# A change to a kernel

A Trainium2 kernel in raw Bass. Each change is traced through the code before it is run; then its result is given, and at the end why.

## The inputs

From the reference program:

~~~python
kernel_name = 'mk_conv_preact_d4_conv_nhwc768_r4_ed9d26'
~~~

The reference program's inputs, by name, type and shape:

~~~text
x: float32 [2, 48, 48, 192]
L0_conv_registers: float32 [16, 192]
L0_conv_qkv_w: float32 [576, 192]
L0_conv_qkv_b: float32 [576]
L0_conv_out_w: float32 [192, 192]
L0_conv_out_b: float32 [192]
L1_conv_in_proj_w: float32 [192, 192]
L1_conv_conv_w: float32 [96, 1, 3, 3]
L1_conv_conv_b: float32 [96]
L1_conv_x_proj_w: float32 [4, 44, 96]
L1_conv_dt_projs_w: float32 [4, 96, 12]
L1_conv_dt_projs_b: float32 [4, 96]
L1_conv_A_logs: float32 [384, 16]
L1_conv_Ds: float32 [384]
L1_conv_out_norm_g: float32 [96]
L1_conv_out_norm_b: float32 [96]
L1_conv_out_proj_w: float32 [192, 96]
L2_conv_in_proj_w: float32 [192, 192]
L2_conv_conv_w: float32 [96, 1, 3, 3]
L2_conv_conv_b: float32 [96]
L2_conv_x_proj_w: float32 [4, 44, 96]
L2_conv_dt_projs_w: float32 [4, 96, 12]
L2_conv_dt_projs_b: float32 [4, 96]
L2_conv_A_logs: float32 [384, 16]
L2_conv_Ds: float32 [384]
L2_conv_out_norm_g: float32 [96]
L2_conv_out_norm_b: float32 [96]
L2_conv_out_proj_w: float32 [192, 96]
L3_conv_qkv_w: float32 [192, 576]
L3_conv_qkv_b: float32 [576]
L3_conv_proj_w: float32 [192, 192]
L3_conv_proj_b: float32 [192]
L3_conv_rel_pos_h: float32 [31, 16]
L3_conv_rel_pos_w: float32 [31, 16]
~~~

## The kernel

This version passes the check below. Parts that the changes do not touch are left out, as marked.

~~~python
from contextlib import ExitStack
import numpy as np
import concourse.bass as bass
from concourse import mybir
F32 = mybir.dt.float32
F16 = mybir.dt.float16
BF16 = mybir.dt.bfloat16
ALU = mybir.AluOpType
ACT = mybir.ActivationFunctionType
AX_X = mybir.AxisListType.X
B, H, W, C = 2, 48, 48, 192
L = H * W
TOK = B * L
CP, CC = 96, 2
# ... lines 15 to 19 left out
CH = 512
LCH = [(s, min(CH, L - s)) for s in range(0, L, CH)]
# ... lines 22 to 31 left out
DI, NS, DT_R, ND = 96, 16, 12, 4
# ... lines 33 to 40 left out
A_MOST, DT_LEAST = 2.0 ** 115, 2.0 ** -109
class Chain:
    def __init__(self, eng, sem, base=0):
        self.eng, self.sem, self.base, self.n = eng, sem, base, 0
    def __call__(self, ins):
        self.n += 1
        ins.then_inc(self.sem, 1)
        self.eng.wait_ge(self.sem, self.base + self.n)
class Scope:
    def __init__(self, nc, name):
        self.nc, self.name, self.stack, self.sems = nc, name, ExitStack(), []
# ... lines 52 to 58 left out
    def sb(self, name, shape, dtype=F32):
        return self.stack.enter_context(self.nc.sbuf_tensor(f"{self.name}_{name}", shape, dtype))
    def ps(self, name, shape, dtype=F32):
        return self.stack.enter_context(self.nc.psum_tensor(f"{self.name}_{name}", shape, dtype))
    def sem(self, name):
        self.sems.append(self.nc.alloc_semaphore(f"{self.name}_{name}"))
        return self.sems[-1]
    def block(self):
        return self.nc.Block()
def group_norm(nc, name, X, XN, group_mean, load=None):
# ... lines 69 to 79 left out
        loaded = s.sem("loaded")
# ... lines 81 to 84 left out
        parts = [(c, b) for c in range(CC) for b in range(B)]
# ... lines 86 to 88 left out
                def _(sp):
                    load(sp, loaded)
# ... lines 91 to 123 left out
            def _(pe):
                pe.wait_ge(channel_ready, 1)
                pe.matmul(gm_ps[:, 0:CC * B], group_mean[:, :], mv[:, :, 0], start=True, stop=True)\
                  .then_inc(gm_ready, 1)
                pe.wait_ge(spread_ready, 1)
                pe.matmul(gv_ps[:, 0:CC * B], group_mean[:, :], spread[:], start=True, stop=True)\
                  .then_inc(gv_ready, 1)
            @block.scalar
            def _(act):
                act.wait_ge(var_ready, 1)
                act.activation(sd[:], sd[:], ACT.Sqrt).then_inc(sd_ready, 1)
                act.wait_ge(affine_ready, 1)
                for n, (c, b) in enumerate(parts):
                    if n % 2 == 0:
                        act.activation(XN[:, c, b * L:(b + 1) * L], X[:, c, b * L:(b + 1) * L],
                                       ACT.Identity, scale=rstd[:, n:n + 1], bias=shift[:, n:n + 1])\
                           .then_inc(xn_act, 1)
                act.wait_ge(xn_act, 2)
# ... lines 142 to 146 left out
        loaded, ready, added, stored = (s.sem(n) for n in ("loaded", "ready", "added", "stored"))
# ... lines 148 to 179 left out
            def _(dve):
                for n, (m, at, w) in enumerate(jobs):
                    dve.wait_ge(ready, n + 1)
                    x = X[:, m, at:at + w]
                    if bias_dram is not None:
                        dve.scalar_tensor_tensor(x, acc[n % 4][:, 0:w], b_sb[:, m:m + 1], x,
                                                 ALU.add, ALU.add).then_inc(added, 1)
                    else:
                        dve.tensor_tensor(x, acc[n % 4][:, 0:w], x, ALU.add).then_inc(added, 1)
                dve.wait_ge(added, len(jobs))
def qk_projection(nc, name, XN, wT, bias_dram, homes, regs=None, q_keep=None, early=(),
                  patches=False, copies=2):
# ... lines 192 to 198 left out
        hi = s.sb("hi", [CP, 2, LK], F16)
        lo = s.sb("lo", [CP, 2, LK], F16)
        acc = [s.ps(f"acc{i}", [CP, CH]) for i in range(4)]
        loaded, ready, valued, rounded, split = (
            s.sem(n) for n in ("loaded", "ready", "valued", "rounded", "split"))
        stored = [s.sem(f"stored{i}") for i in range(2)]
# ... lines 205 to 275 left out
            def _(act):
                for n, (slot, q, c, b, at, w, _) in enumerate(jobs):
                    act.wait_ge(valued, n + 1)
                    if slot >= 2:
                        act.wait_ge(stored[slot % 2], 16 * copies * (slot // 2))
                    act.activation(stored_order(n, hi[:, slot % 2, at:at + w]), home(n, value(n)), ACT.Copy)\
                       .then_inc(rounded, 1)
def v_projection(nc, name, XN, wT, bias_dram, V, regs=None):
    with Scope(nc, name) as s:
        w_sb = s.sb("w", [CP, CC, C])
        bias = s.sb("bias", [128, C])
        r_sb = s.sb("r", [CP, CC, NREG])
        acc = [s.ps(f"acc{i}", [128, CH]) for i in range(4)]
        loaded, ready, done = s.sem("loaded"), s.sem("ready"), s.sem("done")
# ... lines 290 to 293 left out
            def _(sp):
                sp.dma_start(w_sb[:], wT.rearrange("(k p) n -> p k n", p=CP)[:, :, 2 * C:3 * C]).then_inc(loaded, 16)
                sp.dma_start(bias[:], bias_dram[2 * C:3 * C].rearrange("(a n) -> a n", a=1).to_broadcast([128, C]))\
                  .then_inc(loaded, 16)
                if regs is not None:
                    sp.dma_start(r_sb[:], regs.rearrange("(k p) n -> p k n", p=CP)).then_inc(loaded, 16)
                sp.wait_ge(loaded, n_loads)
            @block.tensor
            def _(pe):
                pe.wait_ge(loaded, n_loads)
                for n, (tile, rows) in enumerate(jobs):
                    if n >= 4:
                        pe.wait_ge(done, n - 3)
                    for k in range(CC):
                        src = XN[:, k, tile * 128:(tile + 1) * 128] if rows == 128 else r_sb[:, k, :]
                        mm = pe.matmul(acc[n % 4][0:rows, 0:C], src, w_sb[:, k, :], start=k == 0, stop=k == CC - 1)
                    mm.then_inc(ready, 1)
            @block.vector
            def _(dve):
                dve.wait_ge(loaded, n_loads)
                for n, (tile, rows) in enumerate(jobs):
                    dve.wait_ge(ready, n + 1)
                    dve.tensor_tensor(V[0:rows, tile, :, 0:HD], acc[n % 4][0:rows, 0:C].rearrange("p (h d) -> p h d", d=HD),
                                      bias[0:rows, :].rearrange("p (h d) -> p h d", d=HD), ALU.add)\
                       .then_inc(done, 1)
                dve.wait_ge(done, len(jobs))
# ... lines 320 to 327 left out
def layer0_attention(nc, parts_dram, V, mask_d, eye_bf_d, eye, o_dram, sum_dram):
    HPB = 4
    UP = NPT
    U = 2 * UP
# ... lines 332 to 337 left out
    LEAD = U
    JB = NH // HPB
    LOADS, STORES = 6 * 16, 8 * 16
    with Scope(nc, "l0a") as s:
# ... lines 342 to 353 left out
        consts, ones_set, cleared = s.sem("consts"), s.sem("ones_set"), s.sem("cleared")
        loaded = [s.sem(f"loaded{i}") for i in range(HPB)]
        v_ready = [s.sem(f"v_ready{i}") for i in range(HPB)]
        stored = [s.sem(f"stored{i}") for i in range(2)]
        scored, maxed, exped, evac_dve, evac_act, summed, o_taken = (
            s.sem(n) for n in ("scored", "maxed", "exped", "evac_dve", "evac_act", "summed", "o_taken"))
        turned = [s.sem(f"turned{x}") for x in range(2)]
        def lead(eng, *sems):
            for x in sems:
                eng.sem_inc(x, LEAD)
        def unit(u):
            pair, v = divmod(u, UP)
            return 2 * pair + v % 2, 2 * (v // 2)
# ... lines 367 to 369 left out
        with s.block() as block:
# ... lines 371 to 493 left out
            def _(act):
                lead(act, exped, evac_act)
                def exps(i, u):
# ... lines 497 to 499 left out
                    for x in range(2):
                        last = act.activation(P[:, u % 2, x, :], s_ps[u % 2][:, x, 0:WKR], ACT.Exp,
                                              bias=nmax[:, u % 2, x:x + 1])
                    last.then_inc(exped, 1)
                def take(i, u):
                    act.wait_ge(turned[1], i * U + u + 1 + LEAD)
                    act.wait_ge(summed, i * NQ + u // 2 - 1 + LEAD)
                    evacuate(lambda o, p: act.activation(o, p, ACT.Copy), u, 1).then_inc(evac_act, 1)
                with act.Fori(0, B * JB) as i:
                    for u in range(U + 1):
                        if u < U:
# ... lines 511 to 517 stand in the diff
    with Scope(nc, name) as s:
        w_sb = s.sb("w", [CP, CC, 2 * DI])
# ... lines 520 to 524 left out
        conv = s.sb("conv", [DI, B, L])
        e = s.sb("e", [DI, B, L])
        x_ps = [s.ps(f"x{i}", [DI, CH]) for i in range(3)]
        z_ps = [s.ps(f"zp{i}", [DI, CH]) for i in range(3)]
        c_ps = [s.ps(f"c{i}", [DI, CH]) for i in range(2)]
        loaded, padded, x_ready, placed, z_ready, z_moved, diag_made, taps_summed = (
# ... lines 531 to 536 stand in the diff
        strips = [(b, r) for b in range(B) for r in range(0, H, PH)]
# ... lines 538 to 540 left out
        UNIT = 2 * PH
# ... lines 542 to 544 left out
        with s.block() as block:
            @block.sync
            def _(sp):
                sp.dma_start(w_sb[:], t[pre + "in_wT"].rearrange("(k p) n -> p k n", p=CP)).then_inc(loaded, 16)
                sp.dma_start(cw[:], t[pre + "conv_w"]).then_inc(loaded, 16)
                sp.dma_start(cb[:], t[pre + "conv_b"]).then_inc(loaded, 16)
                for n, (b, r) in enumerate(strips):
# ... lines 552 to 559 stand in the diff
                def project(n, half, out, done):
                    b, r = strips[n]
                    at = b * L + r * W
                    for k in range(CC):
                        mm = pe.matmul(out[:, 0:STRIP], w_sb[:, k, half * DI:(half + 1) * DI],
                                       XN[:, k, at:at + STRIP], start=k == 0, stop=k == CC - 1)
                    mm.then_inc(done, 1)
# ... lines 567 to 571 left out
                for j, (b, r) in enumerate(PE_STRIPS):
# ... lines 573 to 579 left out
                    for k in range(9):
                        mm = pe.matmul(c_ps[j % 2][:, 0:STRIP].rearrange("p (h w) -> p h w", w=W), diag[:, k, :],
# ... lines 582 to 585 left out
            def _(pool):
                pool.memset(pad[:], 0.0).then_inc(padded, 1)
# ... lines 588 to 621 left out
            def _(dve):
# ... lines 623 to 627 left out
                for b, r in DVE_UNITS:
                    dve.wait_ge(placed, placed_for(b, r + UNIT))
                    c = image_of(conv[:, b, :])[:, r:r + UNIT, :]
                    for k in range(9):
                        src = pad[:, b, r + k // 3:r + k // 3 + UNIT, k % 3:k % 3 + W]
                        if k == 0:
                            link(dve.tensor_scalar(c, src, cw[:, 0:1], cb[:, 0:1], ALU.mult, ALU.add))
                        else:
                            link(dve.scalar_tensor_tensor(c, src, cw[:, k:k + 1], c, ALU.mult, ALU.add))
                    dve.sem_inc(tapped, 1)
                for b in range(B):
                    dve.wait_ge(exped, b + 1)
                    dve.tensor_scalar(e[:, b, :], e[:, b, :], 1.0, E_MOST, ALU.add, ALU.min).then_inc(raised, 1)
                for b in range(B):
# ... lines 642 to 850 stand in the diff
    TC = 768
# ... lines 852 to 860 left out
    with Scope(nc, name) as s:
        PICK = s.sb("pick", [DI, NG, 128], BF16)
        SUM = s.sb("sum", [128, NG, 32])
        EYE = s.sb("eye", [DI, DI])
        A = s.sb("a", [128, ND * NN])
# ... lines 866 to 872 left out
        S = s.sb("s", [128, NN, TC])
# ... lines 874 to 879 left out
        consts = s.sem("consts")
        loaded = [s.sem(f"loaded{i}") for i in range(2)]
        rep_loaded = [s.sem(f"rep_loaded{i}") for i in range(2)]
        a_capped, a_exped, a_turned = s.sem("a_capped"), s.sem("a_exped"), s.sem("a_turned")
        du_made, dt_made, exped, multiplied, du_copied, pool_multiplied = (
            s.sem(n) for n in ("du_made", "dt_made", "exped", "multiplied", "du_copied", "pool_multiplied"))
# ... lines 886 to 905 left out
        with s.block() as block:
# ... lines 907 to 1058 left out
            def _(pool):
# ... lines 1060 to 1069 left out
                for st in range(STEPS):
                    k, p, d, c, n = place(st)
                    pool.wait_ge(scanned, st + 1)
                    if st >= NSC:
                        pool.wait_ge(piece_summed, ((st - NSC) // NT + 1) * NT)
# ... lines 1075 to 1095 stand in the diff
        z_loaded = [s.sem(f"z_loaded{b}") for b in range(B)]
        consts, centre_made = s.sem("consts"), s.sem("centre_made")
        centred, kept, squared, varied, logged, rooted, scaled, done = (
            s.sem(n) for n in ("centred", "kept", "squared", "varied", "logged", "rooted", "scaled", "done"))
# ... lines 1100 to 1104 left out
        def piece(buf, n):
            b, at = jobs[n]
            return buf[:, b, at:at + STRIP]
        with s.block() as block:
            @block.sync
# ... lines 1110 to 1123 stand in the diff
                        pe.wait_ge(logged, n - 3)
                    pe.matmul(var_ps[n % 4][:, 0:STRIP], ones_mean[:], piece(y, n), start=True, stop=True)\
                      .then_inc(varied, 1)
                for n in range(NJ + LAG):
                    if n < NJ:
# ... lines 1129 to 1131 left out
                        if n >= 4:
                            pe.wait_ge(kept, n - 3)
# ... lines 1134 to 1140 stand in the diff
                        take_variance(n - LAG)
            @block.scalar
            def _(act):
                for b in range(B):
                    act.wait_ge(z_loaded[b], 16)
                    act.activation(e[:, b, :], z[:, b, :], ACT.Exp, scale=-1.0).then_inc(zexped, 1)
# ... lines 1147 to 1153 stand in the diff
                        act.activation(piece(y, n), piece(yc, n), ACT.Square).then_inc(squared, 1)
                    if n >= LAG:
                        act.wait_ge(varied, n - LAG + 1)
                        act.activation(piece(y, n - LAG), var_ps[(n - LAG) % 4][:, 0:STRIP], ACT.Ln, bias=eps[:, 0:1])\
                           .then_inc(logged, 1)
                for b in range(B):
                    act.wait_ge(zlogged, b + 1)
                    act.activation(e[:, b, :], e[:, b, :], ACT.Exp, scale=-1.0).then_inc(zsigmoid, 1)
                for n in range(NJ):
                    act.wait_ge(logged, n + 1)
                    act.activation(piece(y, n), piece(y, n), ACT.Exp, scale=-0.5).then_inc(rooted, 1)
            @block.vector
            def _(dve):
                def finish(n):
                    b, at = jobs[n]
                    dve.wait_ge(scaled, n + 1)
                    dve.wait_ge(zgated, b + 1)
                    dve.scalar_tensor_tensor(YG[:, 0, b * L + at:b * L + at + STRIP], piece(yc, n), bb[:, 0:1], piece(z, n),
# ... lines 1172 to 1178 stand in the diff
                for n in range(NJ):
                    dve.wait_ge(centred, n + 1)
                    dve.tensor_copy(piece(yc, n), acc[n % 4][:, 0:STRIP]).then_inc(kept, 1)
# ... lines 1182 to 1196 left out
    LEAD = 16
# ... lines 1198 to 1200 left out
        hi = [s.sb(f"hi{i}", [CP, B, L], F16) for i in range(2)]
        lo = [s.sb(f"lo{i}", [CP, B, L], F16) for i in range(2)]
        acc = [s.ps(f"acc{i}", [CP, CH]) for i in range(4)]
        loaded, relative, cleared, ready, rounded, split = (
            s.sem(n) for n in ("loaded", "relative", "cleared", "ready", "rounded", "split"))
        stored = [s.sem(f"stored{i}") for i in range(2)]
        rows = [(grp, kind) for grp in range(2) for kind in range(2)]
        NR = len(rows)
        STORES = 16 * 2 * B
# ... lines 1210 to 1212 left out
        def lead(eng, *sems):
            for x in sems:
                eng.sem_inc(x, LEAD)
# ... lines 1216 to 1248 left out
            def _(pool):
                for x in (hi, lo):
                    for b in range(B):
                        pool.memset(image(x[0], b)[:, RW:H, :], 0.0).then_inc(cleared, 1)
                        pool.memset(image(x[1], b)[:, :, RW:W], 0.0).then_inc(cleared, 1)
# ... lines 1254 to 1282 left out
            def _(dve):
                lead(dve, split)
                dve.wait_ge(loaded, 32)
                dve.tensor_tensor(table[:], table[:], last[:], ALU.subtract).then_inc(relative, 1)
                dve.wait_ge(cleared, 4 * B)
                for c in range(CC):
                    for n, (r, g) in enumerate(jobs):
                        dve.wait_ge(rounded, c * J + n + 1 + LEAD)
                        dve.tensor_tensor(home(n, lo), banked(n), home(n, hi), ALU.subtract).then_inc(split, 1)
def layer3_attention(nc, t, qx_dram, kx_dram, hx_dram, V, eye, o_dram, sum_dram, inv_dram):
    LEAD = 160
# ... lines 1294 to 1296 left out
    NQC = len(LCH)
# ... lines 1298 to 1302 left out
    VAR = RK // 8
# ... lines 1304 to 1309 left out
    NP = 5
    LOADS, SHIFTS, STORES = 16 * (2 * VAR + 1), 16 * VAR, 16 * NQC
    with Scope(nc, "l3a") as s:
        Q = [s.sb(f"q{i}", [KROWS, VAR, L], F16) for i in range(HPB)]
        K = [s.sb(f"k{i}", [KROWS, L], F16) for i in range(HPB)]
        VH = [s.sb(f"vh{i}", [128, KT, ONE]) for i in range(HPB)]
# ... lines 1316 to 1329 left out
        consts, cleared = s.sem("consts"), s.sem("cleared")
        loaded = [s.sem(f"loaded{i}") for i in range(HPB)]
# ... lines 1332 to 1336 left out
        scored, exped, summed, o_taken, mx_made, mx_taken, m_made = (
            s.sem(n) for n in ("scored", "exped", "summed", "o_taken", "mx_made", "mx_taken", "m_made"))
# ... lines 1339 to 1364 left out
        for pos, what in enumerate(ring):
# ... lines 1366 to 1380 left out
        def lead(eng, *sems):
            for x in sems:
                eng.sem_inc(x, START.get(x, LEAD))
# ... lines 1384 to 1628 left out
        loaded = [s.sem(f"loaded{i}") for i in range(len(rows))]
# ... lines 1630 to 1662 left out
def build(nc, t, out):
    with ExitStack() as outer:
        g = Scope(nc, "g")
        outer.enter_context(g)
        X = g.sb("x", [CP, CC, TOK])
        group_mean = g.sb("group_mean", [CP, CP])
        eye = g.sb("eye", [128, 128])
        ones_mean = g.sb("ones_mean", [DI, DI])
        def dram(name, shape, dtype):
            return nc.dram_tensor(name, shape, dtype, kind="Internal").ap()
# ... lines 1673 to 1678 left out
            sp.dma_start(eye[:], t["eye"]).then_inc(sem, 16)
            sp.dma_start(ones_mean[:], t["ones_mean"]).then_inc(sem, 16)
        load.total = 16 * (CC * B + 3)
        with Scope(nc, "l0") as s0:
# ... lines 1683 to 1729 left out
                def _(sp):
                    sp.wait_ge(v_loaded, 16 * B * NPT * (len(CUTS) + 1))
            layer0_attention(nc, parts, V, t["l0_mask"], t["eye_bf"], eye, o_dram, sum_dram)
# ... lines 1733 to 1736 left out
            out_projection(nc, "l0p", X, OT, t["l0_owT"], t["L0_conv_out_b"], CP, CC)
# ... lines 1738 to 1744 stand in the diff
            y_dram = dram(pre + "y", [B * 2 + 1, DI, L], F32)
            with Scope(nc, pre + "u") as su:
                U = su.sb("u", [DI, B, L])
                UT = su.sb("ut", [DI, B, L])
# ... lines 1749 to 1760 stand in the diff
        hx_dram = dram("l3_hx", [BH, RK, 2, L], F16)
        ox_dram = dram("l3_out", [BH + 1, HD, L], F32)
        sum_dram = dram("l3_sums", [BH + 1, L], F32)
        inv_dram = dram("l3_inverses", [BH + 1, L], F32)
# ... lines 1765 to 1768 left out
        with Scope(nc, "l3") as s3:
            V = s3.sb("v", [128, TOK // 128, NH, HD])
            with Scope(nc, "l3q") as sq:
                QF = sq.sb("qf", [CP, CC, TOK])
                with Scope(nc, "l3n") as sn:
                    XN = sn.sb("xn", [CP, CC, TOK])
# ... lines 1775 to 1796 left out
    key, row, col = np.arange(L), np.arange(L) // W, np.arange(L) % W
# ... lines 1798 to 1823 left out
def kernel(**inputs):
# ... lines 1825 to 1827 left out
    turned = lambda m: np.ascontiguousarray(m.T)
    data = {
# ... lines 1830 to 1838 left out
    for kind, n in enumerate(("rel_pos_h", "rel_pos_w")):
        for head in range(HPC):
            at = slice(head * HD, (head + 1) * HD)
            rel[0, at, kind, head // 3, TAB - RW:, head % 3] = w[n][RW - 1::-1].T
            rel[1, at, kind, head // 3, TAB - RW:, head % 3] = w[n][RW:].T
    data["l3_rel"] = rel
    for layer in (1, 2):
        w = {n[8:]: v for n, v in a.items() if n.startswith(f"L{layer}_conv_")}
        p = f"l{layer}_"
# ... lines 1848 to 1858 stand in the diff
        al = w["A_logs"].reshape(2, 2, 3, 4, 8, NS).transpose(4, 5, 1, 0, 3, 2)
        data[p + "A"] = np.ascontiguousarray(al.reshape(128, 48))
        data[p + "norm_g"] = w["out_norm_g"].reshape(DI, 1)
        data[p + "norm_b"] = w["out_norm_b"].reshape(DI, 1)
        data[p + "owT"] = turned(w["out_proj_w"])
# ... lines 1864 to 1870 left out
~~~

## The check

Each version is built for the chip and then run in the instruction-level simulator with its race detector on. The run must end, and the outputs must be finite and agree with the reference within bounds. A version can fail by a data race, a semaphore race, a deadlock, NaN or inf, wrong values, a read of memory that it has not written, or a refusal by the build. The simulator fills memory that was never written with NaN and refuses most reads of bytes that still belong to an earlier tile. The race detector takes semaphore waits and drains, with what follows from them, as order. Queue order serves between TensorE's matmuls and transposes, except in the row-tile case below; on another engine it does not order a compute instruction's write after an earlier compute instruction's read, whatever the distance. It also counts as data races, when nothing orders them, two engines on one PSUM bank and 32-partition quadrant, reads included; two matmuls from different row tiles of one tiling mode into one bank and quadrant; and two Pool instructions in which different Q7 cores both read or both write the same 16 partitions, the cores being counted from each operand's start partition. A wait on an engine's compute instruction covers its earlier compute instructions. Most reads of SBUF or PSUM bytes last written under another tensor's name are refused, padding included.

## Change 1, to the kernel above

~~~diff
--- before.py
+++ after.py
@@ -511,7 +511,7 @@
                             exps(i, u)
                         if u >= 1:
                             take(i, u - 1)
-def ssm_conv(nc, name, XN, t, pre, U, UT, z_dram, eye):
+def ssm_conv(nc, name, XN, t, pre, U, UT, z_dram, u_dram, eye):
     PADW = W + 2
     STRIP = PH * W
     E_MOST = 3e38
@@ -531,6 +531,7 @@
             s.sem(n) for n in ("loaded", "padded", "x_ready", "placed", "z_ready", "z_moved", "diag_made",
                                "taps_summed"))
         z_stored = [s.sem(f"z_stored{i}") for i in range(2)]
+        u_stored = s.sem("u_stored")
         tapped, own, strip_moved, exped, raised, logged, sigmoid, gated, turned = (
             s.sem(n) for n in ("tapped", "own", "strip_moved", "exped", "raised", "logged", "sigmoid", "gated",
                                "turned"))
@@ -552,8 +553,12 @@
                     sp.wait_ge(z_moved, n + 1)
                     at = b * L + r * W
                     sp.dma_start(z_dram[:, at:at + STRIP], z[:, n % 2, :]).then_inc(z_stored[n % 2], 16)
+                for b in range(B):
+                    sp.wait_ge(gated, b + 1)
+                    sp.dma_start(u_dram[b], U[:, b, :]).then_inc(u_stored, 16)
                 for x in z_stored:
                     sp.wait_ge(x, 16 * n_s // 2)
+                sp.wait_ge(u_stored, 16 * B)
             @block.tensor
             def _(pe):
                 pe.wait_ge(loaded, 48)
@@ -642,209 +647,193 @@
                     dve.wait_ge(sigmoid, b + 1)
                     dve.tensor_tensor(U[:, b, :], conv[:, b, :], e[:, b, :], ALU.mult).then_inc(gated, 1)
                 dve.wait_ge(gated, B)
-def ssm_prepare(nc, name, t, pre, U, UT, dt_dram, du_dram, bc_dram, skip_dram):
-    LEAD = 4
+def ssm_prepare(nc, name, t, pre, U, UT, dt_dram, du_dram, bc_dram):
+    UNITS = B * ND
+    WIDE = [(at, min(2 * CH, L - at)) for at in range(0, L, 2 * CH)]
+    NW = len(WIDE)
+    NP = 4
     with Scope(nc, name) as s:
-        wx = s.sb("wx", [DI, ND, CP])
+        wx = s.sb("wx", [DI, ND, 2 * NS])
+        wxdt = s.sb("wxdt", [DT_R, ND, DI])
         wdt = s.sb("wdt", [DT_R, ND, DI])
-        bdt = s.sb("bdt", [DI, ND])
-        Dk = s.sb("dk", [DI, ND])
-        dsum = s.sb("dsum", [DI, 1])
-        skip = s.sb("skip", [DI, L])
-        XD = s.sb("xd", [CP, 2, L])
-        T = s.sb("t", [DI, 2, L])
-        E = s.sb("e", [DI, 2, L])
-        Wb = s.sb("wb", [DI, 2, L])
-        parts = {k: s.sb(f"parts_{k}", [DI, 3, L], BF16) for k in ("t", "u")}
-        xd_ps = [s.ps(f"xd{i}", [CP, CH]) for i in range(4)]
-        dt_ps = [s.ps(f"dt{i}", [DI, CH]) for i in range(4)]
-        loaded = s.sem("loaded")
-        xd_made, xd_taken, dt_made, dt_taken = (s.sem(n) for n in ("xd_made", "xd_taken", "dt_made", "dt_taken"))
-        absed, exped, plus1, delta, logged, softed, dt_done, du_done, dt_held = (
-            s.sem(n) for n in ("absed", "exped", "plus1", "delta", "logged", "softed", "dt_done", "du_done",
-                               "dt_held"))
-        hi = {k: s.sem(f"hi_{k}") for k in parts}
-        rest = {k: s.sem(f"rest_{k}") for k in parts}
-        mid = {k: s.sem(f"mid_{k}") for k in parts}
-        low = {k: s.sem(f"low_{k}") for k in parts}
-        stored = {k: s.sem(f"stored_{k}") for k in ("x0", "x1", *parts)}
-        skipped, skip_stored, skip_own = s.sem("skipped"), s.sem("skip_stored"), s.sem("skip_own")
-        STORES = {"x0": 2 * 16, "x1": 2 * 16, "t": 16, "u": 16}
-        ROUNDS = {"x0": B * ND // 2, "x1": B * ND // 2, "t": B * ND, "u": B * ND}
-        def lead(eng, *sems):
-            for x in sems:
-                eng.sem_inc(x, LEAD)
-        def whole(k, n):
-            return {"t": T, "u": E}[k][:, n % 2, :]
-        SPLITS = ("u", "t")
-        PRODUCTS = [("xd", c) for c in range(4)] + [("dt", 0), ("xd", 4)] + [("dt", c) for c in range(1, 5)]
-        def source(k, b):
-            return (UT if k % 2 else U)[:, bass.ds(b, 1), :]
+        bias = s.sb("bias", [128, ND])
+        weights = s.sb("weights", [DI, ND, 128])
+        T = s.sb("t", [128, 3, L])
+        E = s.sb("e", [DI, 3, L])
+        Wb = s.sb("wb", [DI, L])
+        LN = s.sb("ln", [DI, L])
+        high = {w: s.sb(f"high_{w}", [DI, 2, L], BF16) for w in "tu"}
+        middle = {w: s.sb(f"middle_{w}", [DI, 2, L], BF16) for w in "tu"}
+        low = {w: s.sb(f"low_{w}", [DI, L], BF16) for w in "tu"}
+        x_ps = [s.ps(f"x{i}", [128, 2, CH]) for i in range(NP)]
+        loaded, folded, placed, made, taken = (
+            s.sem(n) for n in ("loaded", "folded", "placed", "made", "taken"))
+        absed, exped, raised, logged, joined, turned = (
+            s.sem(n) for n in ("absed", "exped", "raised", "logged", "joined", "turned"))
+        dt_done, du_done = s.sem("dt_done"), s.sem("du_done")
+        done = {"t": dt_done, "u": du_done}
+        highed, rested, middled, lowed = (
+            {w: s.sem(f"{n}_{w}") for w in "tu"} for n in ("highed", "rested", "middled", "lowed"))
+        bc_stored = [s.sem(f"bc_stored{i}") for i in range(3)]
+        high_stored = [s.sem(f"high_stored{i}") for i in range(2)]
+        middle_stored = [s.sem(f"middle_stored{i}") for i in range(2)]
+        low_stored = s.sem("low_stored")
+        def unit(n):
+            b, r = divmod(n, ND)
+            return b, (0, 2, 1, 3)[r]
+        def source(n):
+            b, k = unit(n)
+            return (UT if k % 2 else U)[:, b, :]
+        def whole(w, n):
+            return {"t": T, "u": E}[w][0:DI, n % 3, :]
         with s.block() as block:
             @block.sync
             def _(sp):
-                sp.dma_start(wx[:], t[pre + "xwT"].rearrange("k p n -> p k n")).then_inc(loaded, 16)
+                sp.dma_start(wx[:], t[pre + "xw_bc"].rearrange("k p n -> p k n")).then_inc(loaded, 16)
+                sp.dma_start(wxdt[:], t[pre + "xw_dt"].rearrange("k p n -> p k n")).then_inc(loaded, 16)
                 sp.dma_start(wdt[:], t[pre + "dtwT"].rearrange("k p n -> p k n")).then_inc(loaded, 16)
-                sp.dma_start(bdt[:], t[pre + "dtb"]).then_inc(loaded, 16)
-                sp.dma_start(Dk[:], t[pre + "D"]).then_inc(loaded, 16)
-                with sp.Fori(0, B) as b:
-                    sp.wait_ge(skipped, b + 1 + LEAD)
-                    sp.dma_start(skip_dram[bass.ds(b, 1), :, :].rearrange("a p l -> (a p) l"), skip[:])\
-                      .then_inc(skip_stored, 16)
-                    for k in range(ND):
-                        n = b * ND + k
-                        at = b * ND + (k % 2) * 2 + k // 2
-                        sp.wait_ge(xd_taken, (n + 1) * len(LCH) + LEAD)
-                        for j, row in enumerate((32, 64)):
-                            sp.dma_start(bc_dram[bass.ds(at * 2 + j, 1), :, :].rearrange("a n l -> (a n) l"),
-                                         XD[row:row + NS, k % 2, :]).then_inc(stored[f"x{k % 2}"], 16)
-                        for w, d in (("u", du_dram), ("t", dt_dram)):
-                            sp.wait_ge(low[w], n + 1 + LEAD)
-                            sp.dma_start(d[bass.ds(at, 1), :, :, :].rearrange("a c p l -> (a p) c l"), parts[w][:])\
-                              .then_inc(stored[w], 16)
-                for w in stored:
-                    sp.wait_ge(stored[w], STORES[w] * ROUNDS[w] + 1)
-                sp.wait_ge(skip_stored, 16 * B + 1)
+                sp.dma_start(bias[0:DI, :], t[pre + "dtb"]).then_inc(loaded, 16)
+                homes = {"t": dt_dram, "u": du_dram}
+                for n in range(UNITS + 2):
+                    if n < UNITS:
+                        sp.wait_ge(taken, (n + 1) * NW)
+                        sp.dma_start(bc_dram[2 * n:2 * n + 2, :, :].rearrange("a n l -> (a n) l"), T[DI:128, n % 3, :])\
+                          .then_inc(bc_stored[n % 3], 16)
+                        for w in "tu":
+                            sp.wait_ge(highed[w], n + 1)
+                            sp.dma_start(homes[w][n, 0, :, :], high[w][:, n % 2, :]).then_inc(high_stored[n % 2], 16)
+                    if 1 <= n <= UNITS:
+                        for w in "tu":
+                            sp.wait_ge(middled[w], n)
+                            sp.dma_start(homes[w][n - 1, 1, :, :], middle[w][:, (n - 1) % 2, :])\
+                              .then_inc(middle_stored[(n - 1) % 2], 16)
+                    if n >= 2:
+                        for w in "tu":
+                            sp.wait_ge(lowed[w], n - 1)
+                            sp.dma_start(homes[w][n - 2, 2, :, :], low[w][:]).then_inc(low_stored, 16)
+                for i, x in enumerate(bc_stored):
+                    sp.wait_ge(x, 16 * len(range(i, UNITS, 3)))
+                for x in (*high_stored, *middle_stored):
+                    sp.wait_ge(x, 32 * UNITS // 2)
+                sp.wait_ge(low_stored, 32 * UNITS)
             @block.tensor
             def _(pe):
                 pe.wait_ge(loaded, 64)
-                lead(pe, xd_made, dt_made)
-                with pe.Fori(0, B) as b:
-                    for k in range(ND):
-                        n = b * ND + k
-                        for what, c in PRODUCTS:
-                            m = n * len(LCH) + c
-                            bank = (k * len(LCH) + c) % 4
-                            at, w = LCH[c]
-                            if what == "xd":
-                                pe.wait_ge(xd_taken, m + LEAD - 3)
-                                pe.matmul(xd_ps[bank][:, 0:w], wx[:, k, :], source(k, b)[:, :, at:at + w],
-                                          start=True, stop=True).then_inc(xd_made, 1)
-                            else:
-                                pe.wait_ge(xd_taken, m + 1 + LEAD)
-                                pe.wait_ge(dt_taken, m + LEAD - 3)
-                                pe.matmul(dt_ps[bank][:, 0:w], wdt[:, k, :], XD[0:DT_R, k % 2, at:at + w],
-                                          start=True, stop=True).then_inc(dt_made, 1)
+                for k in range(ND):
+                    mm = pe.matmul(x_ps[0][0:DI, 0, k * DI:(k + 1) * DI], wxdt[:, k, :], wdt[:, k, :],
+                                   start=True, stop=True)
+                mm.then_inc(folded, 1)
+                pe.wait_ge(placed, 2)
+                for n in range(UNITS):
+                    _, k = unit(n)
+                    for j, (at, w) in enumerate(WIDE):
+                        m = n * NW + j
+                        if m >= NP:
+                            pe.wait_ge(taken, m - NP + 1)
+                        for y in range(0, w, CH):
+                            mm = pe.matmul(x_ps[m % NP][:, y // CH, 0:min(CH, w - y)], weights[:, k, :],
+                                           source(n)[:, at + y:at + min(y + CH, w)], start=True, stop=True)
+                        mm.then_inc(made, 1)
             @block.scalar
             def _(act):
-                act.wait_ge(loaded, 64)
-                lead(act, xd_taken, dt_taken, absed, exped, logged, *hi.values(), *mid.values())
-                for x in stored.values():
-                    act.sem_inc(x, 1)
-                def project(b, k):
-                    n = b * ND + k
-                    act.wait_ge(stored[f"x{k % 2}"], b * (ND // 2 * 32) + k // 2 * 32 + 1)
-                    for c in range(len(LCH) + 1):
-                        m = n * len(LCH) + c
-                        if c < len(LCH):
-                            at, w = LCH[c]
-                            act.wait_ge(xd_made, m + 1 + LEAD)
-                            act.activation(XD[:, k % 2, at:at + w], xd_ps[(k * len(LCH) + c) % 4][:, 0:w], ACT.Copy)\
-                               .then_inc(xd_taken, 1)
-                        if c >= 1:
-                            at, w = LCH[c - 1]
-                            if c == 1:
-                                act.wait_ge(low["t"], n + LEAD - 1)
-                            act.wait_ge(dt_made, m + LEAD)
-                            act.activation(T[:, k % 2, at:at + w], dt_ps[(k * len(LCH) + c - 1) % 4][:, 0:w], ACT.Identity,
-                                           bias=bdt[:, k:k + 1]).then_inc(dt_taken, 1)
-                def soften(b, k):
-                    n = b * ND + k
-                    act.wait_ge(low["u"], n + LEAD - 1)
-                    act.wait_ge(dt_taken, (n + 1) * len(LCH) + LEAD)
-                    act.activation(E[:, k % 2, :], T[:, k % 2, :], ACT.Abs).then_inc(absed, 1)
-                    act.wait_ge(absed, n + 1 + LEAD)
-                    act.activation(E[:, k % 2, :], E[:, k % 2, :], ACT.Exp, scale=-1.0).then_inc(exped, 1)
-                def take_log(b, k):
-                    n = b * ND + k
-                    act.wait_ge(delta, n + 1 + LEAD)
-                    act.activation(Wb[:, k % 2, :], Wb[:, k % 2, :], ACT.Ln).then_inc(logged, 1)
-                def high_parts(b, k):
-                    n = b * ND + k
-                    for w, done in (("u", du_done), ("t", dt_held)):
-                        act.wait_ge(done, n + 1 + LEAD)
-                        act.wait_ge(stored[w], n * STORES[w] + 1)
-                        act.activation(parts[w][:, 0, :], whole(w, k), ACT.Copy).then_inc(hi[w], 1)
-                def middle_parts(b, k):
-                    n = b * ND + k
-                    for w in SPLITS:
-                        act.wait_ge(rest[w], n + 1 + LEAD)
-                        act.activation(parts[w][:, 1, :], whole(w, k), ACT.Copy).then_inc(mid[w], 1)
-                with act.Fori(0, B) as b:
-                    for k in range(ND + 1):
-                        if k < ND:
-                            project(b, k)
-                            soften(b, k)
-                        if k >= 1:
-                            high_parts(b, k - 1)
-                        if k < ND:
-                            take_log(b, k)
-                        if k >= 1:
-                            middle_parts(b, k - 1)
+                act.wait_ge(folded, 1)
+                act.activation(weights[:, :, 0:DI], x_ps[0][0:DI, 0, 0:ND * DI].rearrange("p (k n) -> p k n", n=DI),
+                               ACT.Copy).then_inc(placed, 1)
+                act.wait_ge(placed, 3)
+                def project(n):
+                    _, k = unit(n)
+                    if n >= 3:
+                        act.wait_ge(bc_stored[n % 3], 16 * (n // 3))
+                        act.wait_ge(lowed["t"], n - 2)
+                        act.wait_ge(lowed["u"], n - 2)
+                    for j, (at, w) in enumerate(WIDE):
+                        m = n * NW + j
+                        act.wait_ge(made, m + 1)
+                        out = T[:, n % 3, at:at + w]
+                        src = x_ps[m % NP][:, 0, 0:w] if w <= CH else x_ps[m % NP][:]
+                        if w > CH:
+                            out = out.rearrange("p (y w) -> p y w", w=CH)
+                        act.activation(out, src, ACT.Identity, bias=bias[:, k:k + 1]).then_inc(taken, 1)
+                def exponential(n):
+                    act.wait_ge(taken, (n + 1) * NW)
+                    act.activation(E[:, n % 3, :], T[0:DI, n % 3, :], ACT.Abs).then_inc(absed, 1)
+                    act.wait_ge(absed, n + 1)
+                    act.activation(E[:, n % 3, :], E[:, n % 3, :], ACT.Exp, scale=-1.0).then_inc(exped, 1)
+                def logarithm(n):
+                    act.wait_ge(raised, n + 1)
+                    if n >= 1:
+                        act.wait_ge(dt_done, n)
+                    act.activation(LN[:], Wb[:], ACT.Ln).then_inc(logged, 1)
+                def high_parts(n):
+                    for i, w in enumerate("tu"):
+                        act.wait_ge(done[w], n + 1)
+                        if n >= 2:
+                            act.wait_ge(high_stored[n % 2], 32 * (n // 2))
+                            act.wait_ge(rested[w], n - 1)
+                        act.activation(high[w][:, n % 2, :], whole(w, n), ACT.Copy).then_inc(highed[w], 1)
+                def middle_parts(n):
+                    for w in "tu":
+                        act.wait_ge(rested[w], n + 1)
+                        if n >= 2:
+                            act.wait_ge(middle_stored[n % 2], 32 * (n // 2))
+                            act.wait_ge(lowed[w], n - 1)
+                        act.activation(middle[w][:, n % 2, :], whole(w, n), ACT.Copy).then_inc(middled[w], 1)
+                project(0)
+                exponential(0)
+                logarithm(0)
+                for n in range(UNITS + 1):
+                    if n + 1 < UNITS:
+                        project(n + 1)
+                        exponential(n + 1)
+                    if n < UNITS:
+                        high_parts(n)
+                    if n >= 1:
+                        middle_parts(n - 1)
+                    if n + 1 < UNITS:
+                        logarithm(n + 1)
             @block.vector
             def _(dve):
+                dve.memset(bias[DI:128, :], 0.0).then_inc(placed, 1)
                 dve.wait_ge(loaded, 64)
-                lead(dve, plus1, delta, dt_done, skipped, du_done, dt_held, *low.values())
-                dve.sem_inc(skip_stored, 1)
-                skip_link = Chain(dve, skip_own)
-                skip_link(dve.tensor_reduce(dsum[:], Dk[:], AX_X, ALU.add))
-                def soften(b, k):
-                    n = b * ND + k
-                    if k == 0:
-                        dve.wait_ge(skip_stored, b * 16 + 1)
-                        dve.tensor_scalar(skip[:], U[:, bass.ds(b, 1), :], dsum[:, 0:1], None, ALU.mult)\
-                           .then_inc(skipped, 1)
-                    dve.wait_ge(exped, n + 1 + LEAD)
-                    dve.tensor_scalar(Wb[:, k % 2, :], E[:, k % 2, :], 1.0, None, ALU.add).then_inc(plus1, 1)
-                    dve.wait_ge(plus1, n + 1 + LEAD)
-                    dve.scalar_tensor_tensor(E[:, k % 2, :], Wb[:, k % 2, :], 1.0, E[:, k % 2, :],
-                                             ALU.subtract, ALU.subtract).then_inc(delta, 1)
-                def finish(b, k):
-                    n = b * ND + k
-                    dve.wait_ge(softed, n + 1 + LEAD)
-                    dve.scalar_tensor_tensor(T[:, k % 2, :], T[:, k % 2, :], 0.0, Wb[:, k % 2, :],
-                                             ALU.max, ALU.add).then_inc(dt_done, 1)
-                    dve.wait_ge(dt_done, n + 1 + LEAD)
-                    dve.tensor_tensor(E[:, k % 2, :], T[:, k % 2, :],
-                                      source(k, b).rearrange("p a l -> p (a l)"), ALU.mult)\
-                       .then_inc(du_done, 1)
-                    dve.wait_ge(du_done, n + 1 + LEAD)
-                    dve.tensor_scalar(T[:, k % 2, :], T[:, k % 2, :], DT_LEAST, None, ALU.max)\
-                       .then_inc(dt_held, 1)
-                def low_parts(b, k):
-                    n = b * ND + k
-                    for w in SPLITS:
-                        dve.wait_ge(mid[w], n + 1 + LEAD)
-                        dve.tensor_tensor(parts[w][:, 2, :], whole(w, k), parts[w][:, 1, :], ALU.subtract)\
-                           .then_inc(low[w], 1)
-                with dve.Fori(0, B) as b:
-                    for k in range(ND + 1):
-                        if k < ND:
-                            soften(b, k)
-                        if k >= 1:
-                            low_parts(b, k - 1)
-                        if k < ND:
-                            finish(b, k)
-            @block.gpsimd
-            def _(pool):
-                lead(pool, softed, *rest.values())
-                def soften(b, k):
-                    n = b * ND + k
-                    pool.wait_ge(logged, n + 1 + LEAD)
-                    pool.tensor_tensor(Wb[:, k % 2, :], Wb[:, k % 2, :], E[:, k % 2, :], ALU.subtract)\
-                        .then_inc(softed, 1)
-                def rests(b, k, which):
-                    n = b * ND + k
-                    for w in which:
-                        pool.wait_ge(hi[w], n + 1 + LEAD)
-                        pool.tensor_tensor(whole(w, k), whole(w, k), parts[w][:, 0, :], ALU.subtract)\
-                            .then_inc(rest[w], 1)
-                with pool.Fori(0, B) as b:
-                    for k in range(ND + 1):
-                        if k >= 1:
-                            rests(b, k - 1, SPLITS)
-                        if k < ND:
-                            soften(b, k)
+                dve.tensor_copy(weights[:, :, DI:128], wx[:]).then_inc(placed, 1)
+                def soften(n):
+                    x, e = T[0:DI, n % 3, :], E[:, n % 3, :]
+                    dve.wait_ge(exped, n + 1)
+                    if n >= 1:
+                        dve.wait_ge(logged, n)
+                        dve.wait_ge(turned, n)
+                    dve.tensor_scalar(Wb[:], e, 1.0, None, ALU.add).then_inc(raised, 1)
+                    dve.scalar_tensor_tensor(x, x, DT_LEAST, e, ALU.max, ALU.add).then_inc(joined, 1)
+                    dve.wait_ge(raised, n + 1)
+                    dve.wait_ge(joined, n + 1)
+                    dve.scalar_tensor_tensor(x, Wb[:], 1.0, x, ALU.subtract, ALU.subtract).then_inc(turned, 1)
+                def finish(n):
+                    x = T[0:DI, n % 3, :]
+                    dve.wait_ge(logged, n + 1)
+                    dve.wait_ge(turned, n + 1)
+                    dve.tensor_tensor(x, LN[:], x, ALU.subtract).then_inc(dt_done, 1)
+                    dve.wait_ge(dt_done, n + 1)
+                    dve.tensor_tensor(E[:, n % 3, :], x, source(n), ALU.mult).then_inc(du_done, 1)
+                def rests(n):
+                    for w in "tu":
+                        dve.wait_ge(highed[w], n + 1)
+                        dve.tensor_tensor(whole(w, n), whole(w, n), high[w][:, n % 2, :], ALU.subtract).then_inc(rested[w], 1)
+                def low_parts(n):
+                    for w in "tu":
+                        dve.wait_ge(middled[w], n + 1)
+                        if n >= 1:
+                            dve.wait_ge(low_stored, 32 * n)
+                        dve.tensor_tensor(low[w][:], whole(w, n), middle[w][:, n % 2, :], ALU.subtract).then_inc(lowed[w], 1)
+                soften(0)
+                for n in range(UNITS + 2):
+                    if n < UNITS:
+                        finish(n)
+                    if 1 <= n <= UNITS:
+                        rests(n - 1)
+                    if n >= 2:
+                        low_parts(n - 2)
+                    if n + 1 < UNITS:
+                        soften(n + 1)
 def ssm_scan(nc, name, t, pre, dt_dram, du_dram, bc_dram, y_dram):
     NG, NT = 4, 3
     NN = NG * NT
@@ -1075,21 +1064,24 @@
                     pool.tensor_tensor(SC[:, st % NSC, :], S[:, n, :], REPC[k % 2][:], ALU.mult).then_inc(weighted, 1)
                     if st % NT == 0 and st + NT + GP < STEPS:
                         weigh_inputs(st + NT + GP)
-def ssm_gate(nc, name, t, pre, eye, ones_mean, y_dram, skip_dram, z_dram, YG):
+def ssm_gate(nc, name, t, pre, eye, ones_mean, y_dram, u_dram, z_dram, YG):
     STRIP = PH * W
     E_MOST = 3e38
     LAG = 2
     with Scope(nc, name) as s:
         y = s.sb("y", [DI, B, L])
         yt = s.sb("yt", [DI, B, L])
-        sk = s.sb("sk", [DI, B, L])
+        u = s.sb("u", [DI, B, L])
         z = s.sb("z", [DI, B, L])
         e = s.sb("e", [DI, B, L])
         yc = s.sb("yc", [DI, B, L])
         g = s.sb("g", [DI, 1])
         bb = s.sb("b", [DI, 1])
         eps = s.sb("eps", [DI, 1])
+        Dk = s.sb("dk", [DI, ND])
+        dsum = s.sb("dsum", [DI, 1])
         centre = s.sb("centre", [DI, DI])
+        centre_skip = s.sb("centre_skip", [DI, DI])
         acc = [s.ps(f"acc{i}", [DI, CH]) for i in range(4)]
         var_ps = [s.ps(f"var{i}", [DI, CH]) for i in range(4)]
         loaded = [s.sem(f"loaded{b}") for b in range(B)]
@@ -1110,14 +1102,15 @@
             def _(sp):
                 sp.dma_start(g[:], t[pre + "norm_g"]).then_inc(consts, 16)
                 sp.dma_start(bb[:], t[pre + "norm_b"]).then_inc(consts, 16)
+                sp.dma_start(Dk[:], t[pre + "D"]).then_inc(consts, 16)
                 for b in range(B):
                     sp.dma_start(z[:, b, :], z_dram[:, b * L:(b + 1) * L]).then_inc(z_loaded[b], 16)
                 for b in range(B):
-                    for dst, src in ((y, y_dram[2 * b + 1]), (yt, y_dram[2 * b + 2]), (sk, skip_dram[b])):
+                    for dst, src in ((y, y_dram[2 * b + 1]), (yt, y_dram[2 * b + 2]), (u, u_dram[b])):
                         sp.dma_start(dst[:, b, :], src).then_inc(loaded[b], 16)
             @block.tensor
             def _(pe):
-                pe.wait_ge(centre_made, 2)
+                pe.wait_ge(centre_made, 4)
                 def take_variance(n):
                     pe.wait_ge(squared, n + 1)
                     if n >= 4:
@@ -1134,7 +1127,7 @@
                         turned = yt[:, b, :].rearrange("p (w h) -> p h w", h=H)[:, at // W:at // W + PH, :]
                         out = acc[n % 4][:, 0:STRIP]
                         pe.matmul(out, centre[:], piece(y, n), start=True, stop=False)
-                        pe.matmul(out, centre[:], piece(sk, n), start=False, stop=False)
+                        pe.matmul(out, centre_skip[:], piece(u, n), start=False, stop=False)
                         pe.matmul(out.rearrange("p (h w) -> p h w", w=W), centre[:], turned, start=False, stop=True)\
                           .then_inc(centred, 1)
                     if n >= LAG:
@@ -1147,7 +1140,7 @@
                 for b in range(B):
                     act.wait_ge(zraised, b + 1)
                     act.activation(e[:, b, :], e[:, b, :], ACT.Ln).then_inc(zlogged, 1)
-                act.wait_ge(centre_made, 2)
+                act.wait_ge(centre_made, 4)
                 for n in range(NJ + LAG):
                     if n < NJ:
                         act.wait_ge(kept, n + 1)
@@ -1172,7 +1165,10 @@
                                              ALU.add, ALU.mult).then_inc(done, 1)
                 dve.memset(eps[:], 1e-5).then_inc(centre_made, 1)
                 dve.tensor_tensor(centre[:], eye[0:DI, 0:DI], ones_mean[:], ALU.subtract).then_inc(centre_made, 1)
-                dve.wait_ge(consts, 32)
+                dve.wait_ge(consts, 48)
+                dve.tensor_reduce(dsum[:], Dk[:], AX_X, ALU.add).then_inc(centre_made, 1)
+                dve.wait_ge(centre_made, 3)
+                dve.tensor_scalar(centre_skip[:], centre[:], dsum[:, 0:1], None, ALU.mult).then_inc(centre_made, 1)
                 for b in range(B):
                     dve.wait_ge(zexped, b + 1)
                     dve.tensor_scalar(e[:, b, :], e[:, b, :], 1.0, E_MOST, ALU.add, ALU.min).then_inc(zraised, 1)
@@ -1738,7 +1734,7 @@
         for layer in (1, 2):
             pre = f"l{layer}_"
             z_dram = dram(pre + "z", [DI, TOK], F32)
-            skip_dram = dram(pre + "skip", [B, DI, L], F32)
+            u_dram = dram(pre + "u", [B, DI, L], F32)
             dt_dram = dram(pre + "dtp", [B * ND, 3, DI, L], BF16)
             du_dram = dram(pre + "dup", [B * ND, 3, DI, L], BF16)
             bc_dram = dram(pre + "bcp", [B * ND * 2, NS, L], F32)
@@ -1749,12 +1745,12 @@
                 with Scope(nc, pre + "n") as sn:
                     XN = sn.sb("xn", [CP, CC, TOK])
                     group_norm(nc, f"gn{layer}", X, XN, group_mean)
-                    ssm_conv(nc, pre + "conv", XN, t, pre, U, UT, z_dram, eye)
-                ssm_prepare(nc, pre + "prep", t, pre, U, UT, dt_dram, du_dram, bc_dram, skip_dram)
+                    ssm_conv(nc, pre + "conv", XN, t, pre, U, UT, z_dram, u_dram, eye)
+                ssm_prepare(nc, pre + "prep", t, pre, U, UT, dt_dram, du_dram, bc_dram)
             ssm_scan(nc, pre + "scan", t, pre, dt_dram, du_dram, bc_dram, y_dram)
             with Scope(nc, pre + "o") as so:
                 YG = so.sb("yg", [DI, 1, TOK])
-                ssm_gate(nc, pre + "gate", t, pre, eye, ones_mean, y_dram, skip_dram, z_dram, YG)
+                ssm_gate(nc, pre + "gate", t, pre, eye, ones_mean, y_dram, u_dram, z_dram, YG)
                 out_projection(nc, pre + "proj", X, YG, t[pre + "owT"], None, DI, 1)
         qx_dram = dram("l3_qx", [BH, QROWS, L], F16)
         kx_dram = dram("l3_kx", [BH, 3 * HD, L], F16)
@@ -1848,11 +1844,8 @@
         data[p + "in_wT"] = turned(w["in_proj_w"])
         data[p + "conv_w"] = w["conv_w"].reshape(DI, 9)
         data[p + "conv_b"] = w["conv_b"].reshape(DI, 1)
-        xw = np.zeros((ND, DI, CP), np.float32)
-        xw[:, :, 0:DT_R] = w["x_proj_w"][:, 0:DT_R].transpose(0, 2, 1)
-        xw[:, :, 32:32 + NS] = w["x_proj_w"][:, DT_R:DT_R + NS].transpose(0, 2, 1)
-        xw[:, :, 64:64 + NS] = w["x_proj_w"][:, DT_R + NS:].transpose(0, 2, 1)
-        data[p + "xwT"] = xw
+        data[p + "xw_bc"] = np.ascontiguousarray(w["x_proj_w"][:, DT_R:].transpose(0, 2, 1))
+        data[p + "xw_dt"] = np.ascontiguousarray(w["x_proj_w"][:, 0:DT_R])
         data[p + "dtwT"] = np.ascontiguousarray(w["dt_projs_w"].transpose(0, 2, 1))
         data[p + "dtb"] = turned(w["dt_projs_b"])
         data[p + "D"] = turned(w["Ds"].reshape(ND, DI))
~~~

### Trace

1. Hunks in order.
 - `ssm_conv`: new argument `u_dram`, new semaphore `u_stored`, and two stores of `U[:, b, :]` behind `gated`.
 - `ssm_prepare`: rewritten. New names are `wxdt`, `bias`, `weights`, `T` (three slots, 128 rows), `E`, `Wb`, `LN`, `high`/`middle`/`low`, and `x_ps` (four tiles of two banks). New semaphores include `folded`, `placed`, `made`, `taken`, `joined`, `turned`. The Pool block is gone.
 - `ssm_gate`: `u` replaces `sk`; `Dk`, `dsum`, `centre_skip` added; `centre_made` now counts to 4 and `consts` to 48.
 - `build`: `skip_dram` becomes `u_dram`, and the calls follow.
 - `kernel`: `xw_bc` and `xw_dt` replace `xwT`.

2. `ssm_conv`. Does the store read finished bytes? `sp.wait_ge(gated, b + 1)` follows `dve.tensor_tensor(U[:, b, :], ...).then_inc(gated, 1)`, so b=0 needs 1 and b=1 needs 2. Both increments come from VectorE in program order. The end waits for `u_stored` 32 = two DMAs. No printed later line writes U in this scope. This closes.

3. Space in `ssm_prepare`, bytes per partition. T and E take 27648 each, Wb and LN 9216 each, `high` 18432, `middle` 18432, `low` 9216, and the small tables about 5650, near 125450 in all. U and UT add 36864, X adds 36864, and the global tables about 1280, giving about 200460. The limit is about 208 KiB, so about 12 KiB is spare. PSUM: four tiles of 2 x 512 x 4 = 4096 bytes fill 16 KiB exactly, and each matmul stays within one bank.

4. Folding. `wxdt[:, k, :]` has K=12 and M=96, and `wdt[:, k, :]` is 12 x 96. The product [c, d] is the sum over r of xw[r,c]·dtw[d,r], which is the right stationary layout. Four products occupy columns 0..383 of bank 0 of `x_ps[0]`, each with `start=True`. `first_mm` clears bits but not data, and none of these accumulates, so the values survive. The host shapes agree: `xw_bc` is (4, 96, 32) and `xw_dt` is (4, 12, 96).

5. Assembly of `weights`. Columns 0:96 come from ScalarE: `act.wait_ge(folded, 1)`, then `act.activation(weights[:, :, 0:DI], x_ps[0][0:DI, 0, ...]).then_inc(placed, 1)`. Columns 96:128 come from VectorE: `dve.tensor_copy(weights[:, :, DI:128], wx[:]).then_inc(placed, 1)`. A third increment comes from `dve.memset(bias[DI:128, :], 0.0).then_inc(placed, 1)`. The total is three.

6. Who waits for what? ScalarE waits `act.wait_ge(placed, 3)`, the full total. TensorE waits `pe.wait_ge(placed, 2)`. Can 2 arrive without ScalarE's copy? The memset needs nothing and the VectorE copy needs only `loaded` at 64. Both can finish while TensorE is still in the four fold products, so `placed` is already 2 when TensorE reaches its wait. Alternatively memset plus ScalarE's copy give 2 without the VectorE copy. Either set satisfies it.

7. Consequence at n=0, j=0, m=0. `if m >= NP` is false, so no `taken` wait applies. TensorE reads `weights[:, 0, :]`, all 128 columns, and writes `x_ps[0][:, 0, 0:512]`. Is there another order behind ScalarE's copy? `folded` runs from TensorE to ScalarE only, and nothing else returns before this matmul. So the matmul's read of `weights[:, 0, 0:96]` is unordered with the ScalarE write. Its write into bank 0 of `x_ps[0]` is also unordered with the ScalarE read of the folded products there. The Trainium skill's PSUM page says TensorE writing a bank and quadrant while ScalarE reads it is a collision, and that PSUM must be guarded by bank. In the likely timing columns 0:96 are not yet written either, so the matmul takes unwritten or former bytes.

8. Later trips of the pipeline. At m=4 TensorE waits `taken` ≥ 1, and so on up to m=23 with `taken` ≥ 20; the chunks are 1024, 1024 and 256, so NW=3. `project(3)` reuses slot 0 after `bc_stored[0]` 16 and `lowed` 1 for both letters, which covers T and E. `high_parts(2)` waits `high_stored[0]` 32 (t and u of unit 0) and `rested` 1. `low_parts(1)` waits `low_stored` 32. `soften(n)` waits `logged` n and `turned` n before rewriting Wb, and `logarithm(n)` waits `dt_done` n before rewriting LN. The last trips n=8 and n=9 drain middle and low. These counts meet.

9. Could the engines deadlock? ScalarE runs `project(n+1)` before `high_parts(n)`. For n+1=3 it needs `lowed` 1, made by VectorE's `low_parts(0)` at its n=2, which needs `middled` 1 from ScalarE's trip 1. VectorE reaches it after `finish(2)` and `rests(1)`. `rests(1)` needs `highed` 2, from `high_parts(1)` in ScalarE's trip 1, and `finish(2)` needs `logged` 3, from `logarithm(2)` at the end of that trip. No cycle appears.

10. Values. `soften` forms max(x, least)+e, then (W−1) minus that; `finish` takes LN minus the result, which is ln(1+e) with its rounding correction plus the maximum. Order (0,2,1,3) matches the old `(k % 2) * 2 + k // 2`. The 96-based operands start at legal quadrant bounds.

11. `ssm_gate`. Four VectorE increments on `centre_made`: `eps`, `centre`, `dsum`, `centre_skip`. The wait for 3 precedes `centre_skip`, and both readers wait for 4. `consts` is 48 for three loads. `u_dram` was fully stored before the conv block ended. This part holds.

12. Weighing. The certain fault is `pe.wait_ge(placed, 2)` against three increments. It leaves ScalarE's copy, or VectorE's, unordered with the first projection, both on `weights` and on bank 0 of `x_ps[0]`. On any schedule one pair stays unordered, so a data race is expected first. The same wait is also ambiguous about its increments, and a stale read of `weights` is possible if timing decides, so those reports rank just behind.

Verdict before the run: it fails with a data race (chance of passing: 4 in 100).

### Result

The version failed with a data race.

~~~text
PsumBankConflict: PSUM bank conflict (core 0): Activation READ(l1_prep_x0) and the earlier PE WRITE(l1_prep_x0) both use PSUM bank 0, partitions 0-31, and nothing orders them: the earlier instruction is PE instruction #4203 and engine Activation is only synchronized with PE instructions through #4202.
Prior Instruction I-4402 :  PE Matmult wait:S[l1_prep_placed]>=2 out=[dt.float32@l1_prep_x0_set:[[1024, 128], [1, 512]]] in=[dt.float32@l1_u_u_set:[[4608, 96], [1, 512]], dt.float32@l1_prep_weights_set:[[512, 96], [1, 128]]] start_tensor_calc=True stop_tensor_calc=True tile_size=(128, 128) tile_position=(0, 0) 
Current Instruction I-4465 : ACT Activation wait:S[l1_prep_folded]>=1 out=[dt.float32@l1_prep_weights_set:[[512, 96], [128, 4], [1, 96]]] in=[dt.float32@l1_prep_x0_set:[[1024, 96], [1, 384]], 0, 1, 0] func=ActivationFunctionType.Copy  update:S[l1_prep_placed]++1
~~~

## Trying a fix

Steps 6 and 7 found it: `placed` at 2 admits PE #4203 before ACT's folded copy; `folded` covers only #4202. TensorE needs all 3. Likewise `rests(7)` rewrites T after `highed["t"]`, which follows `dt_done`, not the `du_done` multiply still reading T; `rests` can wait there too.

~~~diff
--- before.py
+++ after.py
@@ -724,5 +724,5 @@
                                    start=True, stop=True)
                 mm.then_inc(folded, 1)
-                pe.wait_ge(placed, 2)
+                pe.wait_ge(placed, 3)
                 for n in range(UNITS):
                     _, k = unit(n)
@@ -816,4 +816,5 @@
                     dve.tensor_tensor(E[:, n % 3, :], x, source(n), ALU.mult).then_inc(du_done, 1)
                 def rests(n):
+                    dve.wait_ge(du_done, n + 1)
                     for w in "tu":
                         dve.wait_ge(highed[w], n + 1)
~~~

Three increments exist, so a wait for 3 puts both copies into `weights` and the read of bank 0 before the first projection. ScalarE's copy needs only `folded`, so no cycle arises. The `du_done` wait counts an earlier VectorE multiply, hence cannot block; units 0 to 6 were already ordered through `logarithm`. No space is added. The remaining risk is numerical agreement or a same-engine reuse in the later, unexercised stages. Chance of passing: 85 in 100.

The patched version passed the check.

The run confirms that the wait for 3 `placed` increments removes the reported fault, in the check and not on a chip, giving up the start ahead of the missing copy. The `du_done` wait adds order that no message asked for. It is redundant for units 0 to 6. For unit 7 it orders the write after the earlier read on one engine, which no wait in change 1 does. "Cannot block" holds only in the sense of deadlock: the wait can hold VectorE until the multiply ends.

## Why change 1 failed

The deciding counts are in the code: a wait below the total of several producers' increments does not ensure all of them. Before the change, `wx` came by DMA under the full `loaded` count of 64, and `xd_taken` and `dt_taken` guarded the banks.

A chip can be harmed, depending on timing. If the projection's write overlaps ScalarE's read, the Trainium skill's PSUM page says that this raises an error and can return wrong data. If the projection runs wholly before the copy, it overwrites the folded products and reads columns of `weights` that the copy has not written. Not run on a chip.

The trace in hindsight. The verdict before the first run was right. Steps 5 to 7 decided it. One detail of step 1 is false: `T`, `E` and `Wb` are not new names, since the old `ssm_prepare` had all three with other shapes. The verdict does not rest on it. Recounts agree: about 200460 bytes of SBUF, NW = 3, and `taken` 20 at m = 23. Step 12's claim that one pair is unordered on any schedule holds, because VectorE's `tensor_copy` follows its `memset`, so a count of 2 cannot consist of both copies. Its "both on `weights` and on bank 0" fits ScalarE's copy only; VectorE's copy does not touch bank 0. The second race it named, on `weights`, is absent from the patched version, as is the ambiguous wait. That version's pass also bears out, in the simulator, the closings on space, deadlock, values and `ssm_gate`. Step 8 did not examine the read of T by the `du_done` multiply before `rests` rewrites T, a pair that no wait in change 1 orders at unit 7; the patched version waits there, so its pass does not test that part of the closing on slot reuse. Step 2's closing on U looked at printed lines only.

To carry over. When a change has several engines increment one semaphore while preparing an operand, compare each wait with the total of increments, and ask which producer a smaller count can leave out. Check also whether the consumer overwrites the PSUM bank that the missing producer still reads.
